# A change to a kernel

A Trainium2 kernel in raw Bass for eight cores. Each change is traced through the code before it is run; then its result is given, and at the end why.

## The inputs

From the reference program:

~~~python
kernel_name = 'mk_sandwich_d1_jaxref_r8_63c741'
_drawn_inputs = setup_inputs
def setup_inputs(seed: int=0):
    np.random.seed(seed)
    _w = jnp.asarray
    def _L0_attn_setup():
        import jax, jax.numpy as jnp
        import numpy as np
        B, N, D = (2, 256, 128)
        H = 16
        HD = D // H
        ROPE_BASE = 10000.0
        def _rotate_half(t):
            t = t.reshape(*t.shape[:-1], -1, 2)
            x1, x2 = (t[..., 0], t[..., 1])
            return jnp.stack((-x2, x1), axis=-1).reshape(*t.shape[:-2], -1)
        def _apply_rope(t, cos, sin):
            return t * cos + _rotate_half(t) * sin
        key = jax.random.key(seed)
        ks = jax.random.split(key, 5)
        s = 0.02
        return {'x': jax.random.normal(ks[0], (B, N, D), dtype=jnp.float32), 'qkv_w': jax.random.normal(ks[1], (3 * D, D), dtype=jnp.float32) * s, 'qkv_b': jax.random.normal(ks[2], (3 * D,), dtype=jnp.float32) * s, 'proj_w': jax.random.normal(ks[3], (D, D), dtype=jnp.float32) * s, 'proj_b': jax.random.normal(ks[4], (D,), dtype=jnp.float32) * s}
    _L0_attn_in = _L0_attn_setup()
    def _L0_ffn_setup():
        import jax, jax.numpy as jnp
        import numpy as np
        D_IN, D_HID = (128, 512)
        def _ternary(key, shape):
            return jax.random.randint(key, shape, -1, 2).astype(jnp.float32)
        def _tlin(x, w, s):
            return jnp.einsum('bsi,oi->bso', x, w) * s
        key = jax.random.key(seed)
        ks = jax.random.split(key, 12)
        inv = lambda fan: 1.0 / np.sqrt(fan).astype(np.float32)
        return {'x': jax.random.normal(ks[0], (4, 256, D_IN), dtype=jnp.float32), 'w1_w': _ternary(ks[1], (D_HID, D_IN)), 'w1_s': jax.random.uniform(ks[2], (D_HID,), dtype=jnp.float32) * inv(D_IN), 'w2_w': _ternary(ks[3], (D_HID, D_IN)), 'w2_s': jax.random.uniform(ks[4], (D_HID,), dtype=jnp.float32) * inv(D_IN), 'h1_w': _ternary(ks[5], (D_HID, D_HID)), 'h1_s': jax.random.uniform(ks[6], (D_HID,), dtype=jnp.float32) * inv(D_HID), 'h2_w': _ternary(ks[7], (D_HID, D_HID)), 'h2_s': jax.random.uniform(ks[8], (D_HID,), dtype=jnp.float32) * inv(D_HID), 'w3_w': _ternary(ks[9], (D_IN, D_HID)), 'w3_s': jax.random.uniform(ks[10], (D_IN,), dtype=jnp.float32) * inv(D_HID)}
    _L0_ffn_in = _L0_ffn_setup()
    _d = {'L0_attn_x': _L0_attn_in['x'], 'L0_attn_qkv_w': _L0_attn_in['qkv_w'], 'L0_attn_qkv_b': _L0_attn_in['qkv_b'], 'L0_attn_proj_w': _L0_attn_in['proj_w'], 'L0_attn_proj_b': _L0_attn_in['proj_b'], 'L0_ffn_w1_w': _L0_ffn_in['w1_w'], 'L0_ffn_w1_s': _L0_ffn_in['w1_s'], 'L0_ffn_w2_w': _L0_ffn_in['w2_w'], 'L0_ffn_w2_s': _L0_ffn_in['w2_s'], 'L0_ffn_h1_w': _L0_ffn_in['h1_w'], 'L0_ffn_h1_s': _L0_ffn_in['h1_s'], 'L0_ffn_h2_w': _L0_ffn_in['h2_w'], 'L0_ffn_h2_s': _L0_ffn_in['h2_s'], 'L0_ffn_w3_w': _L0_ffn_in['w3_w'], 'L0_ffn_w3_s': _L0_ffn_in['w3_s']}
    _x0 = _d['L0_attn_x']
    _d['L0_attn_x'] = jax.random.normal(jax.random.fold_in(jax.random.key(seed), 1), (16, 512, 128), dtype=_x0.dtype)
    del _x0
    return _d
def setup_inputs(seed=0):
    import zlib
    import numpy as np
    out = dict(_drawn_inputs(seed))
    spreads = {}
    factors = {}
    for name, (base, spread) in spreads.items():
        noise = np.random.default_rng([zlib.crc32(name.encode()), seed]).standard_normal(out[name].shape)
        drawn = base * np.exp(spread * noise) if base else spread * noise
        out[name] = jnp.asarray(drawn.astype(out[name].dtype))
    for name, factor in factors.items():
        out[name] = (out[name] * factor).astype(out[name].dtype)
    return out
~~~

## The kernel

This version passes the check below. Parts that the changes do not touch are left out, as marked.

~~~python
from contextlib import ExitStack
import numpy as np
import concourse.bass as bass
from concourse import mybir
F32 = mybir.dt.float32
F32R = mybir.dt.float32r
U16 = mybir.dt.uint16
BF16 = mybir.dt.bfloat16
ALU = mybir.AluOpType
ACT = mybir.ActivationFunctionType
AX_X = mybir.AxisListType.X
CORES = 8
P = 128
ALL_BATCHES, TOKENS, D = 16, 512, 128
BATCHES = ALL_BATCHES // CORES
HEADS, HD = 16, 8
HIDDEN = 512
TILES = TOKENS // P
PER = 4
GROUPS = HEADS // PER
ROWS = P // PER
# ... lines 22 to 28 left out
UNITS = BATCHES * GROUPS
MAX_BANKS = [(qt, tuple(range(h, h + n))) for qt, n in ((0, 4), (1, 2), (2, 1), (3, 1)) for h in range(0, PER, n)]
EXP_BANKS = [(kt, tuple(range(h, h + n))) for kt, n in ((3, 4), (2, 2), (1, 1), (0, 1)) for h in range(0, PER, n)]
STEPS = len(MAX_BANKS)
# ... lines 33 to 35 left out
PV_LAGS = (23, 3), (23, 2), (25, 1), (29, 0)
ROWS_LAG, TURN_LAG, NORM_LAG = 30, 31, 31
# ... lines 38 to 45 stand in the diff
HALF_ROWS = ROWS // PAIR
V_COLS = PER * ROWS + HALF_ROWS
MAIN_STEPS = MAX_END + 3
# ... lines 49 to 60 stand in the diff
TOKEN_HALVES = [slice(t0 * P, t1 * P) for _, t0, t1 in OUT_BANKS[1]]
LAST_BANKS = HIDDEN_BANKS[(4 * KT - 1) % len(HIDDEN_BANKS)], BANK_S + 2
W_COLS = {"w1": HIDDEN, "w2": HIDDEN, "h1": KT * HIDDEN, "h2": KT * HIDDEN, "w3": KT * D}
W_AT = {}
# ... lines 65 to 67 left out
    _at += _n
W_ALL = _at
# ... lines 70 to 101 stand in the diff
def build(nc, x_in, qkv_w, proj_w, qkv_b, proj_b, ffn_w, ffn_s, rope, out):
    ctx = ExitStack()
    with ctx:
        def sb(name, shape, dt=F32):
            return ctx.enter_context(nc.sbuf_tensor(name, shape, dt))
        def sem(name):
            return ctx.enter_context(nc.semaphore(name))
        banks = ctx.enter_context(nc.psum_tensor("banks", [P, 8, 512], F32))
        bank_o = banks[:, BANK_O]
        wqkv = sb("wqkv", [P, 3 * D])
        wproj = sb("wproj", [P, D])
        qkvb = sb("qkvb", [P, 3 * D])
        projb = sb("projb", [P, D])
        ropes = sb("ropes", [P, 2 * TILES, 2 * HD])
        ident = sb("ident", [P, P])
        ident_r = sb("ident_r", [P, P], F32R)
        all_ones = sb("all_ones", [P, P])
        later = sb("later", [P, TOKENS])
        neg_half = sb("neg_half", [P, TILES])
# ... lines 121 to 128 stand in the diff
        kT_flat = sb("kT_flat", [P, TOKENS], F32R)
        alone_all = sb("alone_all", [P, KRING * PER * TOKENS], F32R)
# ... lines 131 to 133 left out
        qrows = qrows_all[:].rearrange("p (b t h r) -> p b t h r", b=BATCHES, t=TILES, h=HEADS)
        qrows_c = qrows_all[:].rearrange("p (b t c) -> p b t c", b=BATCHES, t=TILES)
        krows = krows_all[:].rearrange("p (t h r) -> p t h r", t=TILES, h=HEADS)
# ... lines 137 to 139 left out
        v_sb = sb("v_sb", [P, BATCHES, TILES, GROUPS, V_COLS])
# ... lines 141 to 147 left out
        turned = y[:].rearrange("p (e a) d -> p e a d", e=2)
        stats = sb("stats", [P, TILES, 6])
# ... lines 150 to 155 stand in the diff
        work = sb("work", [P, 10 * TOKENS])
        any_lo = sb("any_lo", [P, 2 * W_PIECES])
# ... lines 158 to 168 left out
        h0_hi, h0_lo = hidden(qrows_all, 0), hidden(qrows_all, 1)
        h1_lo, h1_hi = hidden(alone_all, 0), hidden(alone_all, 1)
# ... lines 171 to 177 stand in the diff
        alone_cleared = sem("alone_cleared")
        w_in = [sem(f"w_in{n}") for n in range(W_PIECES)]
        masks_cleared = sem("masks_cleared")
        consts_made = sem("consts_made")
        rows_cleared = sem("rows_cleared")
        v_cleared = sem("v_cleared")
# ... lines 184 to 186 left out
        ln_mean = sem("ln_mean")
        ln_var = sem("ln_var")
        ln_rstd = sem("ln_rstd")
        ln_done = sem("ln_done")
        centred = sem("centred")
        f_full = [sem(f"f_full{r}") for r in range(len(F_BANKS))]
        f_empty = [sem(f"f_empty{r}") for r in range(len(F_BANKS))]
        bias_added = sem("bias_added")
        rope_dve = sem("rope_dve")
        rope_pool = sem("rope_pool")
        hi_ready = sem("hi_ready")
        lo_ready = sem("lo_ready")
# ... lines 199 to 225 left out
        y_scaled = sem("y_scaled")
        y_scaled_act = sem("y_scaled_act")
# ... lines 228 to 238 stand in the diff
            u, rest = divmod(s - lag, STEPS)
            return u if rest == 0 and 0 <= u < UNITS else None
# ... lines 241 to 246 left out
        def _(sp):
            half = TILES // 2
            sp.dma_start(x_sb[:, 0, 0:half], x_in[0][:, 0:half]).then_inc(x_in_sem[0], 16)
            sp.wait_ge(x_in_sem[0], 16 * 2)
            sp.dma_start(x_sb[:, 1], x_in[1]).then_inc(x_in_sem[1], 16)
            for n in range(W_PIECES):
                piece = slice(n * W_CUT, (n + 1) * W_CUT)
                sp.dma_start(ffn_f32[:, piece], ffn_w[:, piece]).then_inc(w_in[n], 16)
# ... lines 255 to 263 stand in the diff
                for head in range(PER):
                    r = slice(ROWS * head, ROWS * (head + 1))
                    sp.dma_start(kT[r, u % KRING, head, :].bitcast(F32),
                                 kT_flat[r, :].bitcast(F32)).then_inc(alone_in[u % KRING], 16)
            for n in range(2 * BATCHES):
                b, tiles = n // 2, slice(n % 2 * half, (n % 2 + 1) * half)
                sp.wait_ge(out_ready, n + 1)
# ... lines 271 to 273 left out
        def _(pool):
# ... lines 275 to 277 left out
            nc.gpsimd.memset(later[:], 0.0).then_inc(masks_cleared, 1)
# ... lines 279 to 282 left out
            nc.gpsimd.affine_select(out=later[:, TOKENS - P:], in_=later[:, TOKENS - P:], compare_op=ALU.is_ge,
                                    fill=MASKED, base=0, pattern=[[-1, P]],
# ... lines 285 to 311 stand in the diff
            def h0_low(o):
                pool.wait_ge(h0_hi_ready, o + 1)
                nc.gpsimd.tensor_tensor(h0_lo[:, o, :], h0_f[:, o, :], h0_hi[:, o, :].bitcast(F32),
                                        ALU.subtract).then_inc(h0_lo_ready, 1)
            def gelu_low(number, o):
# ... lines 317 to 319 left out
                nc.gpsimd.tensor_tensor(lo[:, o, :], gelu_f(n), hi[:, o, :].bitcast(F32),
                                        ALU.subtract).then_inc(gelu_lo, 1)
            nc.gpsimd.memset(v_sb[:, 0], 0.0).then_inc(consts_made, 1)
# ... lines 323 to 335 stand in the diff
                pool.dma_start(w_hi[:, piece], ffn_w[:, piece]).then_inc(w_hi_in[n], 16)
            for s in range(END):
# ... lines 338 to 374 left out
            pool.wait_ge(ln_done, NORMED.index("ffn1") + 1)
            pool.wait_ge(gelu_lo, KT)
            for o in range(KT):
                gelu_low(1, o)
            inverse_root("out0")
# ... lines 380 to 385 stand in the diff
                    nc.tensor.transpose(bank_o[:, 0:P], ident[:], ident[:])
            def transposes(name, source):
                for t in range(TILES):
                    rows_in, dst = source(t), banks[:, F_BANKS[f_bank(name)], t * P:(t + 1) * P]
# ... lines 390 to 393 left out
                last.then_inc(f_full[f_bank(name)], 1)
            def side(name):
                b = f_bank(name)
                bank = banks[:, F_BANKS[b]]
# ... lines 398 to 423 stand in the diff
                elif kind == "m":
                    u = int(arg)
                    batch, g = divmod(u, GROUPS)
                    pe.wait_ge(max_split, 2 * (u + 1))
                    transposes(name, lambda t: qrows_c[:, batch, t, g * P:(g + 1) * P])
                elif kind == "on":
                    pe.wait_ge(o_normed, GROUPS // PAIR * (int(arg) + 1))
                    transposes(name, lambda t: o_tok[:, t, :])
                elif kind == "proj":
# ... lines 433 to 437 left out
                    last.then_inc(f_full[b], 1)
                elif kind == "xt":
                    pe.wait_ge(ln_done, NORMED.index(f"ffn{arg}") + 1)
# ... lines 441 to 447 stand in the diff
                qt, heads = MAX_BANKS[bank]
                n = STEPS * u + bank
                if bank == 0:
                    pe.wait_ge(f_empty[f_bank(f"q{u}")], f_uses(f"q{u}"))
                    if u:
                        pe.wait_ge(alone_in[u % KRING], alone_count(u))
# ... lines 454 to 459 left out
                nc.tensor.matmul(banks[:, BANK_S + n % SRING, 0:len(heads) * nk], qT_max[:, u % 2, qt * P:nk],
                                 kT[:, u % KRING, heads[0]:heads[-1] + 1, 0:nk], start=True, stop=True).then_inc(s_full, 1)
            def exp_scores(u, bank):
                kt, heads = EXP_BANKS[bank]
                n = STEPS * u + bank
                if bank == 0:
# ... lines 466 to 473 stand in the diff
                                            kT[:, u % KRING, head, kt * P:(kt + 1) * P],
                                            qT_exp[:, u % 2, kt * P:TOKENS], start=True, stop=True)
                last.then_inc(e_full, 1)
            def p_v(u, kt):
                batch, g = divmod(u, GROUPS)
# ... lines 479 to 486 stand in the diff
                    last = nc.tensor.matmul(bank_o[ROWS * j:ROWS * (j + 1), kt * P:TOKENS], v,
                                            probs[:, kt, j, 0:TOKENS - kt * P],
# ... lines 489 to 496 left out
            def step(s):
                if s < MAX_END:
                    max_scores(*divmod(s, STEPS))
                if EXP_LAG <= s < END:
# ... lines 501 to 506 stand in the diff
                        p_v(u, kt)
                u = at_lag(s, TURN_LAG)
# ... lines 509 to 646 left out
        def _(act):
# ... lines 648 to 651 left out
            def exp_step(u, bank):
                kt, heads = EXP_BANKS[bank]
                nq, n = TOKENS - kt * P, STEPS * u + bank
                act.wait_ge(e_full, n + 1)
                if u and heads[0] == 0:
                    act.wait_ge(pv_done, TILES * (u - 1) + TILES - kt)
                nc.scalar.activation(probs[:, kt, heads[0]:heads[-1] + 1, 0:nq],
                                     banks[:, BANK_E + n % ERING, 0:len(heads) * nq].rearrange("p (h n) -> p h n", n=nq),
# ... lines 660 to 666 stand in the diff
                last.then_inc(hi_ready, 1)
            def high_last(i, t):
                act.wait_ge(rope_pool, 4 * (TILES + t + 1))
                if i:
                    act.wait_ge(f_empty[f_bank(f"k{GROUPS - 1}")], f_uses(f"k{GROUPS - 1}"))
                high_parts(1, i, (t, t + 1), (0, HEADS))
            def sum_low(n):
                half = slice(n * W_CUT // 2, (n + 1) * W_CUT // 2)
# ... lines 675 to 693 left out
            def gelu(b, number, o):
                n = (2 * b + number) * KT + o
                bank, hi = banks[:, HIDDEN_BANKS[n % len(HIDDEN_BANKS)]], (h1_hi, h2_hi)[number]
                scale = scales[:, (2 + number) * KT + o:(2 + number) * KT + o + 1]
# ... lines 698 to 702 left out
            def gelu_last():
                n, o = 4 * KT - 1, KT - 1
                scale = scales[:, 3 * KT + o:3 * KT + o + 1]
                for half, tokens in enumerate(TOKEN_HALVES):
                    bank = banks[:, LAST_BANKS[half], tokens]
                    act.wait_ge(hidden_full, n + 1 + half)
                    nc.scalar.activation(h2_hi[:, o, tokens], bank, ACT.Gelu, scale=scale)
                    act.wait_ge(gelu_lo, n - 1)
                    nc.scalar.activation(gelu_f(n)[:, tokens], bank, ACT.Gelu, scale=scale).then_inc(gelu_done, 1)
# ... lines 712 to 719 stand in the diff
                    if u >= 2:
                        act.wait_ge(s_full, STEPS * (u - 1))
                    leave_f(name, qT_max[:, u % 2, :])
                elif kind == "k":
                    u = int(arg)
                    if u > 1:
                        act.wait_ge(alone_in[(u - 1) % KRING], alone_count(u - 1))
                    leave_f(name, kT_flat[:])
                elif kind == "qkv":
                    t, b = int(arg[1]), f_bank(name)
                    bank = banks[:, F_BANKS[b]]
# ... lines 731 to 742 stand in the diff
                    leave_f(name, oT[:])
            def left_at(s):
                if s < EXP_LAG:
                    return [name for name in SIDE.get(s, ())]
                ahead = range(s + (LEAVE_AHEAD if s > EXP_LAG else 0), s + LEAVE_AHEAD + 1)
# ... lines 748 to 764 stand in the diff
            for head in range(PER // 2, PER):
# ... lines 766 to 771 stand in the diff
            for s in range(END):
                u = at_lag(s, ROWS_LAG)
                if u is not None and u % PAIR:
                    turn_rows(u // PAIR)
                if s >= EXP_LAG:
# ... lines 777 to 783 stand in the diff
                    leave_f("proj0", y[:].rearrange("p t d -> p (t d)"))
                if s in LOW_SUMS:
# ... lines 786 to 804 left out
            bank, t0, t1 = OUT_BANKS[1][0]
            act.wait_ge(out_full, 2)
            nc.scalar.activation(oT[:, t0 * P:t1 * P], banks[:, bank, 0:(t1 - t0) * P], ACT.Copy,
                                 scale=scales[:, 4 * KT:]).then_inc(y_scaled_act, 1)
        @block.vector
# ... lines 810 to 815 stand in the diff
                nc.vector.memset(head_mask[ROWS * head:ROWS * (head + 1), head:head + 1], 1.0)
            nc.vector.memset(all_q[:, :, SPLIT_ROWS:].bitcast(F32), 0.0)
            nc.vector.memset(all_k[:, :, SCORE_ROWS:].bitcast(F32), 0.0)
            nc.vector.memset(all_k[:, :, SPLIT_ROWS:SCORE_ROWS].bitcast(F32), 1.0).then_inc(rows_cleared, 1)
            def norm_stats(name, source):
                row_stats(source, range(TILES))
                norm_moments(NORMS.index(name))
            def row_stats(source, tiles):
                for t in tiles:
                    last = nc.vector.bn_stats(stats[:, t, :], source[:, t, :])
                if tiles[-1] == TILES - 1:
                    last.then_inc(ln_stats, 1)
            def norm_moments(n):
                dve.wait_ge(ln_stats, n + 1)
                for t in range(TILES):
                    last = nc.vector.bn_aggr(meanvar[:, t, :], stats[:, t, :])
                last.then_inc(ln_mean, 1)
                dve.wait_ge(ln_mean, n + 1)
                nc.vector.tensor_scalar(veps[:], meanvar[:, :, 1], EPS, None, ALU.add).then_inc(ln_var, 1)
            halves = (range(TILES // 2), range(TILES // 2, TILES))
            def norm_rows(name, dst, source, tiles=range(TILES)):
                dve.wait_ge(ln_rstd, NORMS.index(name) + 1)
                for t in tiles:
                    last = nc.vector.tensor_scalar(dst[:, t, :], source[:, t, :], meanvar[:, t, 0:1], rstd[:, t:t + 1],
# ... lines 840 to 883 stand in the diff
            def leave_first_k():
                dve.wait_ge(f_full[f_bank("k0")], f_uses("k0"))
                for head in range(PER // 2):
                    last = nc.vector.tensor_scalar(kT[:, 0, head, :], banks[:, F_BANKS[f_bank("k0")]],
                                                   head_mask[:, head:head + 1], None, ALU.mult)
                last.then_inc(f_empty[f_bank("k0")], 1)
            def max_step(u, bank):
                b, g = divmod(u, GROUPS)
                qt, heads = MAX_BANKS[bank]
# ... lines 893 to 899 left out
            def split_max(u):
                b, g = divmod(u, GROUPS)
                src = rowmax[:, b, :, PER * g:PER * (g + 1)]
                at = qrows[:, b, :, PER * g:PER * (g + 1), :]
# ... lines 904 to 976 left out
            def scale_and_add(name, b, n, done):
                dve.wait_ge(centred, n + 1)
                dve.wait_ge(ln_rstd, NORMS.index(name) + 1)
                for t in range(TILES):
                    last = nc.vector.scalar_tensor_tensor(out=x_sb[:, b, t, :], in0=y[:, t, :],
# ... lines 982 to 985 left out
            def scale_out(b):
                bank, t0, t1 = OUT_BANKS[b][-1]
# ... lines 988 to 994 left out
            def norm_out(b):
# ... lines 996 to 1000 left out
                norm_moments(NORMS.index(f"out{b}"))
# ... lines 1002 to 1020 stand in the diff
                if s < MAX_END:
                    max_step(*divmod(s, STEPS))
# ... lines 1023 to 1033 stand in the diff
                    dve.wait_ge(ffn_in, 16)
                    nc.vector.tensor_scalar(half12[:, 0:KT], scales[:, 0:KT], 0.5, None, ALU.mult).then_inc(half_made, 1)
                    dve.wait_ge(half_made, 1)
                    nc.vector.tensor_tensor(half12[:, KT:2 * KT], half12[:, 0:KT], scales[:, KT:2 * KT],
                                            ALU.mult).then_inc(half_made, 1)
# ... lines 1039 to 1095 left out
def rope_values():
    inv = (1.0 / np.float32(ROPE_BASE) ** (np.arange(0, HD, 2, dtype=np.float32) / np.float32(HD))).astype(np.float32)
# ... lines 1098 to 1104 stand in the diff
    from concourse.bass_utils import run_bass_kernel_spmd
    def k_major(w):
        t = np.asarray(w).T
        return t.reshape(t.shape[0] // P, P, t.shape[1]).transpose(1, 0, 2).reshape(P, -1)
    def rows(v):
# ... lines 1110 to 1130 left out
        return nc.dram_tensor(name, a.shape, mybir.dt.from_np(a.dtype), kind="ExternalInput").ap()
# ... lines 1132 to 1136 left out
~~~

## The check

Each version is built for the chip and then run in the instruction-level simulator with its race detector on. The run must end, and the outputs must be finite and agree with the reference within bounds. A version can fail by a data race, a semaphore race, a deadlock, NaN or inf, wrong values, a read of memory that it has not written, or a refusal by the build. The simulator fills memory that was never written with NaN and refuses most reads of bytes that still belong to an earlier tile.

## Change 1, to the kernel above

~~~diff
--- before.py
+++ after.py
@@ -38,8 +38,10 @@
 END = MAX_END + EXP_LAG
 ERING, SRING = 3, 3
 BANK_E, BANK_S, BANK_F, BANK_O = 0, ERING, ERING + SRING, ERING + SRING + 1
-F_BANKS = (BANK_F, BANK_E + ERING - 1)
-EARLY = 12
+F_BANKS = (BANK_F, BANK_E + 2, BANK_E, BANK_E + 1, BANK_S, BANK_S + 1, BANK_S + 2)
+EARLY_BANKS = {"qkv00": BANK_E, "qkv01": BANK_E + 1, "qkv02": BANK_E + 2, "q0": BANK_S, "k0": BANK_S + 1,
+               "copy0": BANK_S + 2, "xm0": BANK_S, "xn1": BANK_E, "qkv10": BANK_E + 1, "qkv11": BANK_E + 2, "qkv12": BANK_E,
+               "qkv13": BANK_E + 1}
 LEAVE_AHEAD = 1
 KRING = 3
 PAIR = 2
@@ -49,12 +51,13 @@
 ON0_STEP, PROJ0_STEP, Y0_STEPS, XT0_STEP = 66, 71, (74, 75, 76), 95
 GATE_STEPS = (97, 99, 101, 102)
 SCALES_STEP = 35
-FLAG_STEP = 18
-HIGH_STEPS = (17, 28, 39, 50)
-LOW_SUMS = (1, 2, 3, 5, 6, 7, 9, 10)
-LAST_K_STEP, LAST_Q_STEP = 0, 2
-ROPE_STEPS = (0, 0, 17, 21)
-Q_STEPS, K_STEPS = (24, 25, 26, 27), (28, 29, 30, 31)
+FLAG_STEP = 80
+HIGH_STEPS = (33, 40, 51, 62)
+LOW_SUMS = (13, 14, 21, 42, 47, 53, 58, 64)
+FIRST_HIGHS, FIRST_LOWS = 4, 4
+XN1_STEP, QKV1_STEPS = 3, (6, 7, 9, 10)
+ROPE_STEPS = (14, 15, 21, 25)
+K_STEPS, Q_STEPS = (24, 26, 29, 32), (33, 34, 35, 37)
 GATE_BANKS = ((BANK_F, BANK_S + 2), (BANK_S, BANK_S + 1))
 HIDDEN_BANKS = (BANK_E + 1, BANK_E + 2, BANK_E)
 OUT_BANKS = (((BANK_O, 0, TILES),), ((BANK_S, 0, TILES // 2), (BANK_S + 1, TILES // 2, TILES)))
@@ -70,32 +73,34 @@
 W_PIECES = 4
 W_CUT = W_ALL // W_PIECES
 NORMS = ("in0", "in1", "y0", "ffn0", "y1", "ffn1", "out0", "out1")
-NORMED = ("in0", "in1", "ffn0", "ffn1")
+NORMED = ("in1", "ffn0", "ffn1")
 def side_work():
-    at = {-1: ["xn0"] + [f"qkv0{t}" for t in range(TILES)] + ["q0", "k0", "copy0"]}
+    at = {-1: ["xn0", "xm0"] + [f"qkv0{t}" for t in range(TILES)] + ["q0", "k0", "copy0"]}
     def put(step, name):
         at.setdefault(step, []).append(name)
-    put(3, "k1")
+    put(5, "k1")
     for u in range(UNITS):
         put(STEPS * u + M_LAG, f"m{u}")
     for u in range(1, UNITS):
-        put(STEPS * u - 4, f"q{u}")
+        put(STEPS * u - (4 if u > 1 else 3), f"q{u}")
         if u > 1:
             put(STEPS * u - 10, f"k{u}")
-    put(1, "xn1")
+    put(XN1_STEP, "xn1")
     for t in range(TILES):
-        put(4 + 2 * t, f"qkv1{t}")
+        put(QKV1_STEPS[t], f"qkv1{t}")
     for step, name in ((ON0_STEP, "on0"), (PROJ0_STEP, "proj0"), (FLAG_STEP, "flag"), (XT0_STEP, "xt0")):
         put(step, name)
     return at
 SIDE = side_work()
-WARM = {"xn0": 28, "q0": 48}
+WARM_FIRST = 9
+WARM = {"q0": 12}
 WARM_LAST = 10
+WARM_STEPS = {0: 4, 1: 4, 2: 4, 4: 3}
 F_ORDER = [name for step in sorted(SIDE) for name in SIDE[step]] + ["on1", "proj1", "xt1"]
-N_EARLY = sum(len(names) for step, names in SIDE.items() if step < EARLY)
 def f_bank(name):
-    n = F_ORDER.index(name)
-    return n % 2 if n < N_EARLY else 0
+    return F_BANKS.index(EARLY_BANKS.get(name, BANK_F))
+def early_uses(bank):
+    return sum(other == bank for other in EARLY_BANKS.values())
 def f_uses(name, more=1):
     before = F_ORDER[:F_ORDER.index(name)]
     return sum(f_bank(other) == f_bank(name) for other in before) + more
@@ -121,8 +126,8 @@
         x_sb = sb("x_sb", [P, BATCHES, TILES, D])
         xn = sb("xn", [P, TILES, D])
         xnT = sb("xnT", [P, TOKENS])
-        qk = sb("qk", [P, 2, TILES, D])
-        rot = sb("rot", [P, 2, TILES, D])
+        qk = sb("qk", [P, TILES, 2, D])
+        rot = sb("rot", [P, TILES, 2, D])
         q_cols = TILES * HEADS * ROWS
         qrows_all = sb("qrows_all", [P, BATCHES * q_cols], F32R)
         krows_all = sb("krows_all", [P, q_cols], F32R)
@@ -150,6 +155,7 @@
         meanvar = sb("meanvar", [P, TILES, 2])
         veps = sb("veps", [P, TILES])
         rstd = sb("rstd", [P, TILES])
+        rstd_in = sb("rstd_in", [P, BATCHES, TILES])
         scales = sb("scales", [P, 4 * KT + 1])
         half12 = sb("half12", [P, 2 * KT])
         w_hi = sb("w_hi", [P, W_ALL], F32R)
@@ -171,7 +177,14 @@
         h2_hi, h2_lo = hidden(krows_all, 0), hidden(alone_all, 2)
         xt_hi, xt_lo = qT_all[:, 0:TOKENS], qT_all[:, TOKENS:2 * TOKENS]
         x_in_sem = [sem(f"x_in{b}") for b in range(BATCHES)]
+        wqkv_in = sem("wqkv_in")
         consts_in = sem("consts_in")
+        ones_made = sem("ones_made")
+        x_centred = sem("x_centred")
+        qk_left = sem("qk_left")
+        v_biased = sem("v_biased")
+        lo_rest = sem("lo_rest")
+        last_cleared = sem("last_cleared")
         proj_in = sem("proj_in")
         ffn_in = sem("ffn_in")
         alone_in = [sem(f"alone_in{r}") for r in range(KRING)]
@@ -228,11 +241,11 @@
         out_turned = sem("out_turned")
         out_ready = sem("out_ready")
         out_stored = sem("out_stored")
-        tables = ropes[:].rearrange("p (a t) c -> p a t c", a=2)
+        tables = ropes[:].rearrange("p (t a) c -> p t a c", a=2)
         def by_head(rows_of_tile):
             return rows_of_tile.rearrange("p a (h d) -> p a h d", h=HEADS)
         def rope_table(t, start, n, heads):
-            return tables[:, :, t, start:start + n].unsqueeze(2).to_broadcast([P, 2, heads.stop - heads.start, n])
+            return tables[:, t, :, start:start + n].unsqueeze(2).to_broadcast([P, 2, heads.stop - heads.start, n])
         ones_col = v_sb[:, :, :, :, 0:PER * ROWS].rearrange("p b t g (j r) -> p b (t g) j r", r=ROWS)[:, :, :, :, HD]
         SPLITS = ((0, PER), (PER, HEADS))
         def at_lag(s, lag):
@@ -255,9 +268,10 @@
             for dst, src in ((wproj, proj_w), (projb, proj_b)):
                 sp.dma_start(dst[:], src).then_inc(proj_in, 16)
             sp.dma_start(scales[:], ffn_s).then_inc(ffn_in, 16)
-            sp.wait_ge(alone_cleared, 1)
             for u in range(1, UNITS):
                 name = f"k{u}"
+                if u < KRING:
+                    sp.wait_ge((alone_cleared, last_cleared)[u - 1], 1)
                 sp.wait_ge(f_empty[f_bank(name)], f_uses(name))
                 if u >= KRING:
                     sp.wait_ge(e_full, STEPS * (u - KRING + 1))
@@ -285,27 +299,32 @@
                                     channel_multiplier=1).then_inc(consts_made, 1)
             def inverse_root(name):
                 pool.wait_ge(ln_var, NORMS.index(name) + 1)
-                nc.gpsimd.tensor_tensor(rstd[:], veps[:], neg_half[:], ALU.pow).then_inc(ln_rstd, 1)
+                dst = rstd_in[:, NORMS.index(name), :] if name in ("in0", "in1") else rstd[:]
+                nc.gpsimd.tensor_tensor(dst, veps[:], neg_half[:], ALU.pow).then_inc(ln_rstd, 1)
             def rope_tile(b, t):
                 n = b * TILES + t
                 heads = slice(0 if b else PER, HEADS)
-                pool.wait_ge(f_empty[f_bank(f"qkv{b}{t}")], f_uses(f"qkv{b}{t}"))
+                if b:
+                    pool.wait_ge(f_empty[f_bank(f"qkv1{t}")], f_uses(f"qkv1{t}"))
+                else:
+                    pool.wait_ge(qk_left, t + 1)
                 if n:
                     pool.wait_ge(rope_pool, 4 * n)
                 if b:
                     v = v_sb[:, 1, t, :, 0:PER * ROWS].rearrange("p g (j r) -> p g j r", r=ROWS)[:, :, :, 0:HD]
                     nc.gpsimd.tensor_tensor(v, v, qkvb[:, 2 * D:3 * D].rearrange("p (g j d) -> p g j d", g=GROUPS, j=PER),
                                             ALU.add).then_inc(bias_added, 1)
-                    nc.gpsimd.tensor_tensor(qk[:, :, t, :], qk[:, :, t, :],
+                    nc.gpsimd.tensor_tensor(qk[:, t], qk[:, t],
                                             qkvb[:, 0:2 * D].rearrange("p (a d) -> p a d", a=2), ALU.add).then_inc(bias_added, 1)
                     pool.wait_ge(bias_added, 2 * (t + 1))
-                source, dst, part = (by_head(x)[:, :, heads, :] for x in (qk[:, :, t, :], rot[:, :, t, :], turned[:, 0]))
+                source, dst, part = (by_head(x)[:, :, heads, :] for x in (qk[:, t], rot[:, t], turned[:, 0]))
                 nc.gpsimd.tensor_tensor(part[:, :, :, 0:HD:2], source[:, :, :, 1:HD:2], rope_table(t, HD, HD // 2, heads),
                                         ALU.mult).then_inc(rope_pool, 1)
                 nc.gpsimd.tensor_tensor(part[:, :, :, 1:HD:2], source[:, :, :, 0:HD:2],
                                         rope_table(t, HD + HD // 2, HD // 2, heads), ALU.mult).then_inc(rope_pool, 1)
                 if b:
-                    pool.wait_ge(lo_ready, 2 * len(SPLITS))
+                    pool.wait_ge(lo_ready, FIRST_LOWS)
+                    pool.wait_ge(lo_rest, 2)
                 nc.gpsimd.tensor_tensor(dst, source, rope_table(t, 0, HD, heads), ALU.mult).then_inc(rope_pool, 1)
                 pool.wait_ge(rope_pool, 4 * n + 3)
                 nc.gpsimd.tensor_tensor(dst, dst, part, ALU.add).then_inc(rope_pool, 1)
@@ -323,13 +342,36 @@
             inverse_root("in0")
             pool.wait_ge(consts_made, 2)
             nc.gpsimd.memset(ones_col[:, 0], 1.0).then_inc(consts_made, 1)
-            pool.wait_ge(consts_in, 16 * 3)
-            inverse_root("in1")
+            def low_rest(i, n):
+                h0, h1 = SPLITS[1]
+                pool.wait_ge(hi_ready, FIRST_HIGHS + n)
+                src = rot[:, :, i].rearrange("p t (h d) -> p t h d", h=HEADS)[:, :, h0:h1, :]
+                rows, at = (qrows[:, 0], 2 * HD) if i == 0 else (krows, HD)
+                rows = rows[:, :, h0:h1, :]
+                nc.gpsimd.tensor_tensor(rows[:, :, :, at:at + HD], src, rows[:, :, :, 0:HD].bitcast(F32),
+                                        ALU.subtract).then_inc(lo_rest, 1)
+            def v_bias(t):
+                name = f"qkv0{t}"
+                pool.wait_ge(f_empty[f_bank(name)], f_uses(name))
+                v = v_sb[:, 0, t, :, 0:PER * ROWS].rearrange("p g (j r) -> p g j r", r=ROWS)[:, :, :, 0:HD]
+                nc.gpsimd.tensor_tensor(v, v, qkvb[:, 2 * D:3 * D].rearrange("p (g j d) -> p g j d", g=GROUPS, j=PER),
+                                        ALU.add).then_inc(v_biased, 1)
+            pool.wait_ge(consts_in, 16 * 2)
             for t in range(TILES):
                 rope_tile(0, t)
-            nc.gpsimd.memset(all_ones[:], 1.0)
-            pool.wait_ge(v_cleared, 1)
+            pool.wait_ge(ln_mean, NORMS.index("in1") + 1)
+            for name in ("xn0", "xm0"):
+                pool.wait_ge(f_full[f_bank(name)], f_uses(name))
+            nc.gpsimd.tensor_tensor(xn[:], x_sb[:, 1], meanvar[:, :, 0:1].to_broadcast([P, TILES, D]),
+                                    ALU.subtract).then_inc(ln_done, 1)
+            low_rest(1, 1)
+            inverse_root("in1")
+            low_rest(0, 2)
+            pool.wait_ge(v_cleared, 2)
             nc.gpsimd.memset(ones_col[:, 1], 1.0).then_inc(consts_made, 1)
+            nc.gpsimd.memset(alone_all[:, (KRING - 1) * PER * TOKENS:].bitcast(F32), 0.0).then_inc(last_cleared, 1)
+            for t in range(TILES):
+                v_bias(t)
             def weights_high(n):
                 piece = slice(n * W_CUT, (n + 1) * W_CUT)
                 pool.wait_ge(w_in[n], 16)
@@ -380,6 +422,9 @@
             inverse_root("out1")
         @block.tensor
         def _(pe):
+            pe.wait_ge(ones_made, 1)
+            for _ in range(WARM_FIRST):
+                nc.tensor.matmul(bank_o[:, 0:P], all_ones[:], all_ones[:], start=True, stop=True)
             pe.wait_ge(consts_made, 1)
             def keep_warm(n):
                 for _ in range(n):
@@ -398,26 +443,39 @@
                 kind, arg = name.rstrip("0123456789"), name[len(name.rstrip("0123456789")):]
                 if f_uses(name, 0):
                     pe.wait_ge(f_empty[b], f_uses(name, 0))
-                if kind == "xn":
+                if name in ("xn0", "xm0"):
+                    for t in range(TILES // 2):
+                        at = t + (TILES // 2 if kind == "xm" else 0)
+                        pe.wait_ge(x_centred, at + 1)
+                        last = nc.tensor.transpose(bank[:, t * P:(t + 1) * P], xn[:, at, :], ident[:])
+                    last.then_inc(f_full[b], 1)
+                elif kind == "xn":
                     pe.wait_ge(ln_done, NORMED.index(f"in{arg}") + 1)
                     transposes(name, lambda t: xn[:, t, :])
                 elif kind == "qkv":
                     batch, t = int(arg[0]), int(arg[1])
-                    if t == 0:
-                        pe.wait_ge(f_empty[f_bank(f"xn{batch}")], f_uses(f"xn{batch}"))
-                        pe.wait_ge(consts_in, 16 * 3)
+                    if name == "qkv00":
+                        pe.wait_ge(f_empty[f_bank("xn0")], f_uses("xn0"))
+                        pe.wait_ge(wqkv_in, 16)
+                    elif name == "qkv02":
+                        pe.wait_ge(f_empty[f_bank("xm0")], f_uses("xm0"))
+                    elif name == "qkv10":
+                        pe.wait_ge(f_empty[f_bank("xn1")], f_uses("xn1"))
                     nc.tensor.matmul(bank[:, 0:3 * D], xnT[:, t * P:(t + 1) * P], wqkv[:],
                                      start=True, stop=True).then_inc(f_full[b], 1)
                 elif kind in ("q", "k", "copy"):
                     u = int(arg)
                     batch, g = divmod(u, GROUPS)
                     if batch:
-                        parts = 2 * len(SPLITS) + TILES * (1 if kind == "q" else 2)
+                        tiles = TILES * (2 if kind == "q" else 1)
+                        pe.wait_ge(hi_ready, FIRST_HIGHS + 2 + tiles)
+                        pe.wait_ge(lo_ready, FIRST_LOWS + tiles)
+                    elif g == 0:
+                        pe.wait_ge(hi_ready, FIRST_HIGHS - (1 if kind == "q" else 0))
+                        pe.wait_ge(lo_ready, FIRST_LOWS - (1 if kind == "q" else 0))
                     else:
-                        parts = (1, 2) if g == 0 else (4, 3)
-                        parts = parts[0] if kind == "q" else parts[1]
-                    pe.wait_ge(hi_ready, parts)
-                    pe.wait_ge(lo_ready, parts)
+                        pe.wait_ge(hi_ready, FIRST_HIGHS + (2 if kind == "q" else 1))
+                        pe.wait_ge(lo_rest, 2 if kind == "q" else 1)
                     pe.wait_ge(rows_cleared, 1)
                     source = qrows_c[:, batch] if kind == "q" else krows_c
                     transposes(name, lambda t: source[:, t, g * P:(g + 1) * P])
@@ -441,7 +499,6 @@
                     transposes(name, lambda t: xn[:, t, :])
                 elif kind == "flag":
                     pe.wait_ge(lo_summed, 2 * W_PIECES)
-                    pe.wait_ge(consts_made, 4)
                     nc.tensor.matmul(bank[:, 0:2 * W_PIECES], all_ones[:], any_lo[:], start=True,
                                      stop=True).then_inc(f_full[b], 1)
             def max_scores(u, bank):
@@ -466,8 +523,8 @@
                     pe.wait_ge(f_empty[f_bank(f"m{u}")], f_uses(f"m{u}"))
                 if n >= ERING:
                     pe.wait_ge(exp_done, n - ERING + 1)
-                elif n == ERING - 1:
-                    pe.wait_ge(f_empty[1], N_EARLY // 2)
+                else:
+                    pe.wait_ge(f_empty[F_BANKS.index(BANK_E + n)], early_uses(BANK_E + n))
                 nq = TOKENS - kt * P
                 for i, head in enumerate(heads):
                     last = nc.tensor.matmul(banks[:, BANK_E + n % ERING, i * nq:(i + 1) * nq],
@@ -479,8 +536,11 @@
                 pe.wait_ge(causal_done, TILES * u + TILES - kt)
                 if kt == TILES - 1 and u >= PAIR and u % PAIR == 0:
                     pe.wait_ge(o_normed, u // PAIR)
-                if batch and g == 0 and kt == TILES - 1:
-                    pe.wait_ge(bias_added, 2 * TILES)
+                if g == 0 and kt == TILES - 1:
+                    if batch:
+                        pe.wait_ge(bias_added, 2 * TILES)
+                    else:
+                        pe.wait_ge(v_biased, TILES)
                 for j in range(PER):
                     at = g * V_COLS + j * ROWS - u % PAIR * HALF_ROWS
                     v = v_sb[:, batch, kt].rearrange("p g c -> p (g c)")[:, at:at + ROWS]
@@ -501,6 +561,7 @@
                     exp_scores(*divmod(s - EXP_LAG, STEPS))
                 for name in SIDE.get(s, ()):
                     side(name)
+                keep_warm(WARM_STEPS.get(s, 0))
                 for lag, kt in PV_LAGS:
                     u = at_lag(s, lag)
                     if u is not None:
@@ -660,7 +721,7 @@
                                      ACT.Exp, scale=SCALE).then_inc(exp_done, 1)
             def high_parts(b, i, tiles, heads):
                 (t0, t1), (h0, h1) = tiles, heads
-                src = rot[:, i, t0:t1].rearrange("p t (h d) -> p t h d", h=HEADS)[:, :, h0:h1, :]
+                src = rot[:, t0:t1, i].rearrange("p t (h d) -> p t h d", h=HEADS)[:, :, h0:h1, :]
                 rows = (qrows[:, b] if i == 0 else krows)[:, t0:t1, h0:h1, :]
                 for at in (0, (1 if i == 0 else 2) * HD):
                     last = nc.scalar.activation(rows[:, :, :, at:at + HD], src, ACT.Copy)
@@ -712,8 +773,7 @@
             def leave(name):
                 kind, arg = name.rstrip("0123456789"), name[len(name.rstrip("0123456789")):]
                 if kind == "xn":
-                    if int(arg):
-                        act.wait_ge(f_full[f_bank("qkv03")], f_uses("qkv03"))
+                    act.wait_ge(f_full[f_bank("qkv03")], f_uses("qkv03"))
                     leave_f(name, xnT[:])
                 elif kind == "q":
                     u = int(arg)
@@ -731,12 +791,14 @@
                     act.wait_ge(f_full[b], f_uses(name))
                     if t == 0:
                         act.wait_ge(rope_pool, 4 * TILES)
-                        act.wait_ge(rope_dve, 4)
+                        act.wait_ge(rope_dve, 8)
                         act.wait_ge(consts_made, 4)
-                    nc.scalar.activation(qk[:, :, t, :], bank[:, 0:2 * D].rearrange("p (a d) -> p a d", a=2), ACT.Copy)
+                        act.wait_ge(ln_rstd, NORMS.index("in1") + 1)
+                    nc.scalar.activation(qk[:, t], bank[:, 0:2 * D].rearrange("p (a d) -> p a d", a=2), ACT.Copy,
+                                         scale=rstd_in[:, 1, t:t + 1])
                     v = v_sb[:, 1, t, :, 0:PER * ROWS].rearrange("p g (j r) -> p g j r", r=ROWS)[:, :, :, 0:HD]
                     nc.scalar.activation(v, bank[:, 2 * D:3 * D].rearrange("p (g j d) -> p g j d", g=GROUPS, j=PER),
-                                         ACT.Copy).then_inc(f_empty[b], 1)
+                                         ACT.Copy, scale=rstd_in[:, 1, t:t + 1]).then_inc(f_empty[b], 1)
                 elif kind == "m":
                     leave_f(name, qT_exp[:, int(arg) % 2, :])
                 elif kind == "on":
@@ -748,17 +810,36 @@
                 return [name for a in ahead for name in SIDE.get(a, ())]
             half = TILES // 2
             act.dma_start(x_sb[:, 0, half:], x_in[0][:, half:]).then_inc(x_in_sem[0], 16)
-            for dst, src in ((wqkv[:], qkv_w), (ropes[:].rearrange("p t c -> p (t c)"), rope), (qkvb[:], qkv_b)):
+            act.dma_start(wqkv[:], qkv_w).then_inc(wqkv_in, 16)
+            for dst, src in ((ropes[:].rearrange("p t c -> p (t c)"), rope), (qkvb[:], qkv_b)):
                 act.dma_start(dst, src).then_inc(consts_in, 16)
+            def clear_v(tiles):
+                nc.scalar.activation(v_sb[:, 1, tiles].rearrange("p t g c -> p (t g c)"),
+                                     later[:, 0:1].to_broadcast([P, half * GROUPS * V_COLS]), ACT.Copy).then_inc(v_cleared, 1)
+            def leave_v0(t):
+                b = f_bank(f"qkv0{t}")
+                act.wait_ge(f_full[b], f_uses(f"qkv0{t}"))
+                act.wait_ge(qk_left, t + 1)
+                v = v_sb[:, 0, t, :, 0:PER * ROWS].rearrange("p g (j r) -> p g j r", r=ROWS)[:, :, :, 0:HD]
+                nc.scalar.activation(v, banks[:, F_BANKS[b], 2 * D:3 * D].rearrange("p (g j d) -> p g j d", g=GROUPS, j=PER),
+                                     ACT.Copy, scale=rstd_in[:, 0, t:t + 1]).then_inc(f_empty[b], 1)
             act.wait_ge(consts_made, 1)
-            nc.scalar.activation(v_sb[:, 1].rearrange("p t g c -> p (t g c)"),
-                                 later[:, 0:1].to_broadcast([P, TILES * GROUPS * V_COLS]), ACT.Copy).then_inc(v_cleared, 1)
-            nc.scalar.activation(alone_all[:, PER * TOKENS:],
-                                 later[:, 0:1].to_broadcast([P, (KRING - 1) * PER * TOKENS]), ACT.Copy).then_inc(alone_cleared, 1)
-            leave("xn0")
-            act.wait_ge(rope_dve, 4)
-            high_parts(0, 0, (0, TILES), SPLITS[0])
-            high_parts(0, 1, (0, TILES), SPLITS[0])
+            clear_v(slice(0, half))
+            for n, name in enumerate(("xn0", "xm0")):
+                b = f_bank(name)
+                act.wait_ge(f_full[b], f_uses(name))
+                nc.scalar.activation(xnT[:, n * half * P:(n + 1) * half * P], banks[:, F_BANKS[b], 0:half * P],
+                                     ACT.Copy).then_inc(f_empty[b], 1)
+            clear_v(slice(half, TILES))
+            act.wait_ge(ln_rstd, NORMS.index("in0") + 1)
+            act.wait_ge(consts_made, 2)
+            for n in range(2):
+                tiles = range(n * half, (n + 1) * half)
+                for t in tiles:
+                    leave_v0(t)
+                act.wait_ge(rope_dve, 4 * (n + 1))
+                high_parts(0, 0, (tiles.start, tiles.stop), SPLITS[0])
+                high_parts(0, 1, (tiles.start, tiles.stop), SPLITS[0])
             leave("q0")
             act.wait_ge(f_full[f_bank("copy0")], f_uses("copy0"))
             act.wait_ge(rows_cleared, 1)
@@ -766,6 +847,8 @@
                 last = nc.scalar.activation(kT[:, 0, head, :], banks[:, F_BANKS[f_bank("copy0")]], ACT.Copy,
                                             scale=head_mask[:, head:head + 1])
             last.then_inc(f_empty[f_bank("copy0")], 1)
+            nc.scalar.activation(alone_all[:, PER * TOKENS:2 * PER * TOKENS],
+                                 later[:, 0:1].to_broadcast([P, PER * TOKENS]), ACT.Copy).then_inc(alone_cleared, 1)
             act.wait_ge(rope_pool, 4 * TILES)
             high_parts(0, 1, (0, TILES), SPLITS[1])
             high_parts(0, 0, (0, TILES), SPLITS[1])
@@ -777,7 +860,7 @@
                     exp_step(*divmod(s - EXP_LAG, STEPS))
                 for name in left_at(s):
                     leave(name)
-                for i, steps in enumerate((Q_STEPS, K_STEPS)):
+                for i, steps in ((1, K_STEPS), (0, Q_STEPS)):
                     if s in steps:
                         high_last(i, steps.index(s))
                 if s == PROJ0_STEP:
@@ -810,6 +893,7 @@
         def _(dve):
             all_q = qrows_all[:].rearrange("p (h r) -> p h r", r=ROWS)
             all_k = krows_all[:].rearrange("p (h r) -> p h r", r=ROWS)
+            nc.vector.memset(all_ones[:], 1.0).then_inc(ones_made, 1)
             nc.vector.memset(head_mask[:], 0.0).then_inc(mask_cleared, 1)
             dve.wait_ge(mask_cleared, 1)
             for head in range(PER):
@@ -840,44 +924,43 @@
                                                    ALU.subtract, ALU.mult)
                 if tiles[-1] == TILES - 1:
                     last.then_inc(ln_done, 1)
-            def leave_qkv(t):
+            def leave_qk(t):
                 name = f"qkv0{t}"
                 bank = banks[:, F_BANKS[f_bank(name)]]
                 dve.wait_ge(f_full[f_bank(name)], f_uses(name))
-                nc.vector.tensor_tensor(qk[:, :, t, :], bank[:, 0:2 * D].rearrange("p (a d) -> p a d", a=2),
-                                        qkvb[:, 0:2 * D].rearrange("p (a d) -> p a d", a=2), ALU.add)
-                v = v_sb[:, 0, t, :, 0:PER * ROWS].rearrange("p g (j r) -> p g j r", r=ROWS)[:, :, :, 0:HD]
-                nc.vector.tensor_tensor(v, bank[:, 2 * D:3 * D].rearrange("p (g j d) -> p g j d", g=GROUPS, j=PER),
-                                        qkvb[:, 2 * D:3 * D].rearrange("p (g j d) -> p g j d", g=GROUPS, j=PER),
-                                        ALU.add).then_inc(f_empty[f_bank(name)], 1)
-            def rope_first():
+                nc.vector.scalar_tensor_tensor(out=qk[:, t], in0=bank[:, 0:2 * D].rearrange("p (a d) -> p a d", a=2),
+                                               scalar=rstd_in[:, 0, t:t + 1],
+                                               in1=qkvb[:, 0:2 * D].rearrange("p (a d) -> p a d", a=2),
+                                               op0=ALU.mult, op1=ALU.add).then_inc(qk_left, 1)
+            def rope_first(half):
+                rows = slice(half * TILES, (half + 1) * TILES)
                 cols = slice(0, PER * HD)
-                source, dst = (x[:].rearrange("p a t d -> p (a t) d")[:, :, cols].rearrange("p n (h d) -> p n h d", d=HD)
+                source, dst = (x[:].rearrange("p t a d -> p (t a) d")[:, rows, cols].rearrange("p n (h d) -> p n h d", d=HD)
                                for x in (qk, rot))
-                part = turned[:, 1].rearrange("p a d -> p (a d)").rearrange("p (n h d) -> p n h d", h=PER, d=HD)
+                part = turned[:, 1].rearrange("p a d -> p (a d)").rearrange("p (n h d) -> p n h d", h=PER, d=HD)[:, rows]
                 def table(start, n):
-                    return ropes[:, :, start:start + n].unsqueeze(2).to_broadcast([P, 2 * TILES, PER, n])
-                dve.wait_ge(f_empty[f_bank("qkv02")], f_uses("qkv02"))
-                dve.wait_ge(f_empty[f_bank("qkv03")], f_uses("qkv03"))
+                    return ropes[:, rows, start:start + n].unsqueeze(2).to_broadcast([P, TILES, PER, n])
+                dve.wait_ge(qk_left, (half + 1) * TILES // 2)
                 nc.vector.tensor_tensor(part[:, :, :, 0:HD:2], source[:, :, :, 1:HD:2], table(HD, HD // 2),
                                         ALU.mult).then_inc(rope_dve, 1)
                 nc.vector.tensor_tensor(part[:, :, :, 1:HD:2], source[:, :, :, 0:HD:2], table(HD + HD // 2, HD // 2),
                                         ALU.mult).then_inc(rope_dve, 1)
                 nc.vector.tensor_tensor(dst, source, table(0, HD), ALU.mult).then_inc(rope_dve, 1)
-                dve.wait_ge(rope_dve, 3)
+                dve.wait_ge(rope_dve, 4 * half + 3)
                 nc.vector.tensor_tensor(dst, dst, part, ALU.add).then_inc(rope_dve, 1)
-            def low_part(i, number):
-                h0, h1 = SPLITS[number]
-                dve.wait_ge(hi_ready, (i + 1, 4 - i)[number])
-                src = rot[:, i].rearrange("p t (h d) -> p t h d", h=HEADS)[:, :, h0:h1, :]
+            def low_first(i, half):
+                dve.wait_ge(hi_ready, 2 * half + i + 1)
+                tiles = slice(half * TILES // 2, (half + 1) * TILES // 2)
+                h0, h1 = SPLITS[0]
+                src = rot[:, tiles, i].rearrange("p t (h d) -> p t h d", h=HEADS)[:, :, h0:h1, :]
                 rows, at = (qrows[:, 0], 2 * HD) if i == 0 else (krows, HD)
-                rows = rows[:, :, h0:h1, :]
+                rows = rows[:, tiles, h0:h1, :]
                 nc.vector.tensor_tensor(rows[:, :, :, at:at + HD], src, rows[:, :, :, 0:HD].bitcast(F32),
                                         ALU.subtract).then_inc(lo_ready, 1)
             def low_tile(i, t):
-                n = i * TILES + t
-                dve.wait_ge(hi_ready, 2 * len(SPLITS) + n + 1)
-                src = rot[:, i, t, :].rearrange("p (h d) -> p h d", h=HEADS)
+                n = (1 - i) * TILES + t
+                dve.wait_ge(hi_ready, FIRST_HIGHS + 2 + n + 1)
+                src = rot[:, t, i, :].rearrange("p (h d) -> p h d", h=HEADS)
                 rows, at = (qrows[:, 1], 2 * HD) if i == 0 else (krows, HD)
                 nc.vector.tensor_tensor(rows[:, t, :, at:at + HD], src, rows[:, t, :, 0:HD].bitcast(F32),
                                         ALU.subtract).then_inc(lo_ready, 1)
@@ -1002,19 +1085,25 @@
                 centre(lambda t: out_rows(b, t))
             dve.wait_ge(x_in_sem[0], 16 * 2)
             norm_stats("in0", x_sb[:, 0])
-            norm_rows("in0", xn, x_sb[:, 0])
+            for t in range(TILES):
+                nc.vector.tensor_scalar(xn[:, t, :], x_sb[:, 0, t, :], meanvar[:, t, 0:1], None,
+                                        ALU.subtract).then_inc(x_centred, 1)
+            dve.wait_ge(consts_in, 16 * 2)
+            dve.wait_ge(ln_rstd, NORMS.index("in0") + 1)
+            for half, tiles in enumerate(halves):
+                for t in tiles:
+                    leave_qk(t)
+                rope_first(half)
+                if half == 0:
+                    low_first(0, 0)
+                    low_first(1, 0)
             dve.wait_ge(x_in_sem[1], 16)
-            norm_stats("in1", x_sb[:, 1])
-            dve.wait_ge(consts_in, 16 * 3)
-            dve.wait_ge(consts_made, 3)
-            for t in range(TILES):
-                leave_qkv(t)
-            rope_first()
-            low_part(0, 0)
-            low_part(1, 0)
+            row_stats(x_sb[:, 1], halves[0])
+            low_first(0, 1)
+            low_first(1, 1)
+            row_stats(x_sb[:, 1], halves[1])
             leave_first_k()
-            dve.wait_ge(f_full[f_bank("xn0")], f_uses("xn0"))
-            norm_rows("in1", xn, x_sb[:, 1])
+            norm_moments(NORMS.index("in1"))
             for s in range(END):
                 if s % STEPS == 0 and 0 < s <= MAX_END:
                     split_max(s // STEPS - 1)
@@ -1023,11 +1112,7 @@
                 u = at_lag(s, NORM_LAG)
                 if u is not None and u % PAIR:
                     norm_o(u // PAIR)
-                if s == LAST_K_STEP:
-                    low_part(1, 1)
-                if s == LAST_Q_STEP:
-                    low_part(0, 1)
-                for i, steps in enumerate((Q_STEPS, K_STEPS)):
+                for i, steps in ((1, K_STEPS), (0, Q_STEPS)):
                     if s in steps:
                         low_tile(i, steps.index(s))
                 if s == SCALES_STEP:
@@ -1098,7 +1183,7 @@
     f = np.arange(TOKENS, dtype=np.float32)[:, None] * inv[None, :]
     c, s = np.cos(f).astype(np.float32), np.sin(f).astype(np.float32)
     t = np.concatenate([np.repeat(c, 2, axis=1), -s, s], axis=1).reshape(TILES, P, 2 * HD).transpose(1, 0, 2)
-    return np.ascontiguousarray(np.concatenate([t, t], axis=1).reshape(P, -1))
+    return np.ascontiguousarray(np.repeat(t, 2, axis=1).reshape(P, -1))
 def kernel(L0_attn_x, L0_attn_qkv_w, L0_attn_qkv_b, L0_attn_proj_w, L0_attn_proj_b, L0_ffn_w1_w, L0_ffn_w1_s,
            L0_ffn_w2_w, L0_ffn_w2_s, L0_ffn_h1_w, L0_ffn_h1_s, L0_ffn_h2_w, L0_ffn_h2_s, L0_ffn_w3_w, L0_ffn_w3_s):
     import concourse.bacc as bacc
~~~

### Trace

1. The hunks in order.
- Constants: `F_BANKS` grows to seven banks. `EARLY_BANKS` is new. The step tables move.
- `side_work`/`f_bank`: adds "xm0", `early_uses` and new steps. "in0" leaves `NORMED`.
- Buffers: `qk` and `rot` become [P, TILES, 2, D]. `rstd_in` is added (8 floats). Six semaphores are new.
- Tables: `(t a)` order. SP: the clears are split between `alone_cleared` and `last_cleared`.
- Pool: `rstd_in`, `qk_left`, `low_rest`, `v_bias`, the in1 centring and the last ring slot.
- PE: warm matmuls, split x transposes, new hi/lo counts, new waits for exp banks and `v_biased`.
- ACT: `clear_v` twice, `leave_v0`, half-wise high parts, `scale=rstd_in`.
- DVE: `all_ones`, centring without rstd, `leave_qk`, half-wise rope and lows. Host: `np.repeat`.

2. Bank use. `MAX_BANKS` gives STEPS = 1+2+4+4 = 11. `F_ORDER` opens xn0(F), xm0(S), qkv00(E0), qkv01(E1), qkv02(E2), qkv03(F), q0(S), k0(S+1), copy0(S+2), xn1(E0, step 3), k1(F, 5), qkv10(E1, 6), qkv11(E2, 7), q1(F, 8), qkv12(E0, 9), qkv13(E1, 10). Uses of E0, E1, E2 are 3, 3, 2. `early_uses(BANK_E + n)` returns exactly these for n = 0, 1, 2, and `f_empty` reaches them when ACT leaves qkv12, qkv13 and qkv11. The first exp matmul therefore cannot enter a bank still being read. `EXP_LAG` is unprinted. The old cutoff `EARLY = 12` suggests a value past 10, but does not prove it.

3. Score banks. Could `max_scores(0, 0)` overwrite q0 in S? It waits `f_empty[f_bank("q0")]` at `f_uses("q0")` = 2 (xm0, q0), both from ACT. Step 1 takes S+1, k0's bank. The wait for k0 and copy0 stands in lines 454-459, left out. Step 0 reads all four heads of `kT`, so it has to depend on both; the exact wording is unseen.

4. Two readers of one bank. `leave_qk` on DVE and `leave_v0` on ACT both read the bank of qkv0t, and the Trainium skill's PSUM page makes even read against read a collision. `leave_v0` has `act.wait_ge(qk_left, t + 1)`, and `qk_left` rides on the DVE read itself. PE re-enters only after the ACT increment of `f_empty`. Closed.

5. Input normalisation. DVE writes `xn[:, t]` and increments `x_centred` for t = 0..3. PE waits at+1: 1, 2 for xn0 and 3, 4 for xm0. ACT fills `xnT` columns 0..255, then 256..511. qkv00 waits for xn0 and `wqkv_in` 16; qkv02 waits for xm0. Dropping rstd is exact algebra: tokens are partitions of the qkv output, so `(x-mean)W` times `rstd_in[:, b, t:t+1]` plus bias equals the old form. DVE uses mult then add. Batch 1 scales on ACT, then adds bias on Pool.

6. Batch 1 reuse. Does Pool overwrite `xn` too soon? It waits `f_full` of xn0 and xm0, each attached to the last transpose. `meanvar` is covered by `ln_mean` 2. `veps` is rewritten by DVE only after `ln_rstd` 1, which DVE awaited. `stats` is rewritten by DVE only after its own wait for `ln_mean` 1, which the last `bn_aggr` raises. `xnT` is rewritten after `f_full` of qkv03. `NORMED.index("in1") + 1` = 1 matches Pool's single increment, and ffn0 then wants 2.

7. Rope halves. `rope_first(0)` takes rows 0:4 of `(t a)`, which are tiles 0 and 1 with q and k, after `qk_left` 2. `rope_first(1)` takes 4:8 after 4. The counts are 3 then 4, and 7 then 8, as `4 * half + 3` says. `part` is 8x4x8 = 256 floats in `turned[:, 1]`, while Pool uses `turned[:, 0]`. DVE writes heads 0-3 of `rot`, Pool heads 4-15. `np.repeat(t, 2, axis=1)` gives each tile twice in succession, matching `(t a)`.

8. hi/lo counts. ACT increments `hi_ready`: q half 0 = 1, k half 0 = 2, q half 1 = 3, k half 1 = 4, k rest = 5, q rest = 6. DVE lows wait `2 * half + i + 1` = 1, 2, 3, 4 and raise `lo_ready` in that order. q0 needs 3 and 3; k0 and copy0 need 4 and 4. `low_rest(1, 1)` waits 5 and `low_rest(0, 2)` waits 6. k1 wants `lo_rest` 1 and q1 wants 2. In batch 1, k tiles are hi 7..10 and q tiles 11..14. `low_tile` waits 7+n with n = (1-i)*4+t. k4 wants hi 10, lo 8; q4 wants 14, 12. All agree.

9. A cycle at the start? ACT's first high parts need `rope_dve` 4. DVE gives that before `low_first(0, 0)` waits for ACT. ACT's qkv02 leave needs `qk_left` 3, which follows those lows. Pool's rope tiles need only `qk_left`, the tables and itself. Pool's in1 centring needs DVE's `norm_moments`, before DVE's loop and with no Pool wait beyond in0. ACT's rest highs need `rope_pool` 16 and precede its loop. No loop closes.

10. Middle trips. k3 stands at step 23, K tiles at 24, 26, 29, 32, k4 at 34. Q tiles end at 37, q4 is at 40. `high_last` waits for k3 before rewriting `krows`. ACT leaves k4 at its step 33, after high parts 7..10. DVE's step 32 low needs only ACT's step 32. `rot` for batch 1 is guarded by `lo_ready` 4 and `lo_rest` 2, whose waits cover ACT's six high reads.

11. V and ring slots. The `v_sb[:, 0]` memset makes `consts_made` 2, which ACT awaits. `v_bias` waits for each ACT write, and `p_v` for unit 0 waits `v_biased` 4. `ones_col` 1 follows `v_cleared` 2; ACT's qkv10 leave waits `consts_made` 4, reached without needing that leave. SP waits `alone_cleared` for slot 1 and `last_cleared` for slot 2; slot 0 is filled by both engines. The GpSimd page demands a wait where another core's bytes are read; these Pool operations stay on their own partitions, and Pool still waits `consts_made` 2 after the `v_sb[:, 0]` memset before it writes those bytes again.

12. Weights and warming. `all_ones` is written by DVE before `ones_made`, so the dropped flag wait is covered. Warm work lands in `bank_o`, before any unit's P·V. `weights_high` waits `w_in` and casts by DMA from HBM into `w_hi`. `sum_low` now runs up to step 64. Whether `ffn_f32` or its scratch shares bytes with something written after step 12 stands in left-out lines. The flag at 80 still follows the sums and precedes the gates at 97.

13. Weighing. No printed line yields a fault. The riskiest new access is the shared read of the qkv0t bank by DVE and ACT, closed by `act.wait_ge(qk_left, t + 1)`. The remaining doubt is the unseen aliasing around `ffn_f32` and the unprinted first-unit score waits. The forecast is a pass.

Verdict before the run: it passes the check (chance of passing: 79 in 100).

### Result

The version passed the check. It also gave the right result on a Trainium2 chip.

## Why change 1 passed

A near version failed with a data race:

~~~text
PsumBankConflict: PSUM bank conflict (core 0): Activation READ(banks) and the earlier PE WRITE(banks) both use PSUM bank 6, partitions 0-31, and nothing orders them: the earlier instruction is PE instruction #13 and engine Activation is only synchronized with PE instructions through #11.
Prior Instruction I-365 :  PE Matmult wait:S[x_centred]>=4 out=[dt.float32@banks_set+3456:[[4096, 128], [1, 128]]] in=[dt.float32@ident_set:[[128, 128], [1, 128]], dt.float32@xn_set+384:[[512, 128], [1, 128]]] start_tensor_calc=True stop_tensor_calc=True is_transpose=True tile_size=(128, 128) tile_position=(0, 0)  update:S[f_full0]++1
[cut]
~~~

From that version to this one (the hunks that bear on the fault; 2 others are left out):

~~~diff
--- before.py
+++ after.py
@@ -41,5 +41,5 @@
 F_BANKS = (BANK_F, BANK_E + 2, BANK_E, BANK_E + 1, BANK_S, BANK_S + 1, BANK_S + 2)
 EARLY_BANKS = {"qkv00": BANK_E, "qkv01": BANK_E + 1, "qkv02": BANK_E + 2, "q0": BANK_S, "k0": BANK_S + 1,
-               "copy0": BANK_S + 2, "xn1": BANK_E, "qkv10": BANK_E + 1, "qkv11": BANK_E + 2, "qkv12": BANK_E,
+               "copy0": BANK_S + 2, "xm0": BANK_S, "xn1": BANK_E, "qkv10": BANK_E + 1, "qkv11": BANK_E + 2, "qkv12": BANK_E,
                "qkv13": BANK_E + 1}
 LEAVE_AHEAD = 1
@@ -76,5 +76,5 @@
 NORMED = ("in1", "ffn0", "ffn1")
 def side_work():
-    at = {-1: ["xn0"] + [f"qkv0{t}" for t in range(TILES)] + ["q0", "k0", "copy0"]}
+    at = {-1: ["xn0", "xm0"] + [f"qkv0{t}" for t in range(TILES)] + ["q0", "k0", "copy0"]}
     def put(step, name):
         at.setdefault(step, []).append(name)
@@ -445,10 +444,9 @@
                 if f_uses(name, 0):
                     pe.wait_ge(f_empty[b], f_uses(name, 0))
-                if name == "xn0":
-                    for t in range(TILES):
-                        pe.wait_ge(x_centred, t + 1)
-                        last = nc.tensor.transpose(bank[:, t * P:(t + 1) * P], xn[:, t, :], ident[:])
-                        if t == TILES // 2 - 1:
-                            last.then_inc(x_half_turned, 1)
+                if name in ("xn0", "xm0"):
+                    for t in range(TILES // 2):
+                        at = t + (TILES // 2 if kind == "xm" else 0)
+                        pe.wait_ge(x_centred, at + 1)
+                        last = nc.tensor.transpose(bank[:, t * P:(t + 1) * P], xn[:, at, :], ident[:])
                     last.then_inc(f_full[b], 1)
                 elif kind == "xn":
@@ -458,8 +456,10 @@
                     batch, t = int(arg[0]), int(arg[1])
                     if name == "qkv00":
-                        pe.wait_ge(xnT_half, 1)
+                        pe.wait_ge(f_empty[f_bank("xn0")], f_uses("xn0"))
                         pe.wait_ge(wqkv_in, 16)
-                    elif name in ("qkv02", "qkv10"):
-                        pe.wait_ge(f_empty[f_bank(f"xn{batch}")], f_uses(f"xn{batch}"))
+                    elif name == "qkv02":
+                        pe.wait_ge(f_empty[f_bank("xm0")], f_uses("xm0"))
+                    elif name == "qkv10":
+                        pe.wait_ge(f_empty[f_bank("xn1")], f_uses("xn1"))
                     nc.tensor.matmul(bank[:, 0:3 * D], xnT[:, t * P:(t + 1) * P], wqkv[:],
                                      start=True, stop=True).then_inc(f_full[b], 1)
@@ -826,9 +826,9 @@
             act.wait_ge(consts_made, 1)
             clear_v(slice(0, half))
-            turned_x = banks[:, F_BANKS[f_bank("xn0")]]
-            act.wait_ge(x_half_turned, 1)
-            nc.scalar.activation(xnT[:, 0:half * P], turned_x[:, 0:half * P], ACT.Copy).then_inc(xnT_half, 1)
-            act.wait_ge(f_full[f_bank("xn0")], f_uses("xn0"))
-            nc.scalar.activation(xnT[:, half * P:], turned_x[:, half * P:], ACT.Copy).then_inc(f_empty[f_bank("xn0")], 1)
+            for n, name in enumerate(("xn0", "xm0")):
+                b = f_bank(name)
+                act.wait_ge(f_full[b], f_uses(name))
+                nc.scalar.activation(xnT[:, n * half * P:(n + 1) * half * P], banks[:, F_BANKS[b], 0:half * P],
+                                     ACT.Copy).then_inc(f_empty[b], 1)
             clear_v(slice(half, TILES))
             act.wait_ge(ln_rstd, NORMS.index("in0") + 1)
~~~

The easiest place to break was the early start on the turned input: ACT copies the first half while PE still transposes the second. In the near version, all four transposes wrote `bank[:, t * P:(t + 1) * P]` of one bank, and ACT read the first half after `act.wait_ge(x_half_turned, 1)`. The message names PE #13, waiting `x_centred` >= 4, writing at element 3456 = 6 × 512 + 384. That is tile 3 in bank 6, `BANK_F`. Activation was synchronized only through #11. The columns differ, but the bank and partitions are shared.

The deciding rule stands in the message and in the Trainium skill's PSUM page: accesses by two engines must be ordered by bank × quadrant, not by address.

The passing version gives "xm0" its own bank through `"xm0": BANK_S`; "xn0" stays in `BANK_F`. Each gets two transposes, and `last.then_inc(f_full[b], 1)` follows the second. ACT waits `act.wait_ge(f_full[b], f_uses(name))` for each, so no transpose is left in the bank it reads while PE fills the other. PE reuses `BANK_F` for qkv03 and `BANK_S` for q0 only after `f_empty`.

The trace in hindsight. The forecast was right. Step 2 placed xn0 in F and xm0 in S, and step 5 paired the transposes, but neither said why two banks are needed while ACT reads one and PE writes the other. Step 13 called the shared DVE and ACT read of the qkv0t bank the riskiest access; the trace never named the overlap of ACT's early read with PE's later transposes, which is the fault of the near version. Step 1 is false at "Six semaphores are new": seven are newly declared by name (`wqkv_in`, `ones_made`, `x_centred`, `qk_left`, `v_biased`, `lo_rest`, `last_cleared`), and `f_full` and `f_empty` grow from two to seven each. Step 2's exp lag, step 3's first score waits and step 12's `ffn_f32` aliasing rested on left-out lines; the result shows no fault there.

To carry over. When a change lets one engine start reading part of a PSUM bank early, check whether the writer still has writes to come in that same bank and quadrant; disjoint columns do not help, while a separate bank with its own completion count does.
